# Retuning the two-layer interleave: a shorter lag of layer 1 behind layer 0, and new lead times for its q/k ring loads

A Trainium2 kernel in raw Bass, reviewed for correctness before it was run.

## The reference

~~~python
import numpy as np
import jax
import jax.numpy as jnp
def _softmax(x, axis=-1):
    return jax.nn.softmax(x, axis=axis)
def _gelu(x):
    return jax.nn.gelu(x, approximate=True)
def _silu(x):
    return jax.nn.silu(x)
def _sigmoid(x):
    return jax.nn.sigmoid(x)
def _layernorm(x, axis=-1, eps=1e-05):
    m = jnp.mean(x, axis=axis, keepdims=True)
    v = jnp.var(x, axis=axis, keepdims=True)
    return (x - m) / jnp.sqrt(v + eps)
def _scatter_add(tgt, idx, src, axis=0):
    return tgt.at[idx].add(src)
def _segment_sum(src, seg, n):
    return jax.ops.segment_sum(src, seg, n)
kernel_name = 'mk_xattn_seq_d2_seqx_r4_21ef65'
def setup_inputs(seed: int=0):
    np.random.seed(seed)
    _w = jnp.asarray
    def _rec_inputs():
        import jax
        import jax.numpy as jnp
        _rk = jax.random.key(seed)
        x = -0.000719 + 1.001 * jax.random.normal(jax.random.fold_in(_rk, 1), (4, 512, 320), jnp.float32)
        _lenS = 512 - jax.random.randint(jax.random.fold_in(_rk, 7), (4,), 0, max(1, 512 // 4) + 1, jnp.int32)
        _lenS2 = 1024 - jax.random.randint(jax.random.fold_in(_rk, 8), (4,), 0, max(1, 1024 // 4) + 1, jnp.int32)
        _ctx_2048P = jax.random.normal(jax.random.fold_in(_rk, 11), (4, 16, 512), jnp.float32)
        _ctx_2048c = jax.random.dirichlet(jax.random.fold_in(_rk, 511), 0.3 * jnp.ones((16,), jnp.float32), (4, 1024))
        _ctx_2048t = jnp.einsum('bsk,bkd->bsd', _ctx_2048c, _ctx_2048P)
        _ctx_2048t = _ctx_2048t * jax.lax.rsqrt(jnp.mean(jnp.square(_ctx_2048t)) + 1e-12) * 0.953939
        ctx_2048 = 0.00257118 + 0.99863 * (_ctx_2048t + 0.3 * jax.random.normal(jax.random.fold_in(_rk, 611), (4, 1024, 512), jnp.float32))
        fside_S_0 = jax.random.uniform(jax.random.fold_in(_rk, 12), (512,), jnp.float32, 0.0, 0.999706)
        return (x, ctx_2048, fside_S_0)
    x, ctx_2048, fside_S_0 = _rec_inputs()
    def _L0_xattn_setup():
        import jax, jax.numpy as jnp
        import numpy as np
        HEADS = 20
        NUM_TOKENS = 4
        IP_SCALE = 1.0
        SEM_SCALE = 0.5
        RESCALE = 1.0
        EPS = 1e-12
        def _l2norm(x, axis=-1):
            n = jnp.sqrt(jnp.sum(x * x, axis=axis, keepdims=True))
            return x / jnp.maximum(n, EPS)
        key = jax.random.key(seed)
        ks = jax.random.split(key, 10)
        B, S, C = (2, 256, 320)
        T, E = (81, 512)
        inp = {'hidden_states': jax.random.normal(ks[0], (B, S, C), jnp.float32), 'encoder_hidden_states': jax.random.normal(ks[1], (B, T, E), jnp.float32), 'spatial_mask': jax.random.uniform(ks[2], (S,), jnp.float32), 'W_q': jax.random.normal(ks[3], (C, C), jnp.float32) * C ** (-0.5), 'W_k': jax.random.normal(ks[4], (E, C), jnp.float32) * E ** (-0.5), 'W_v': jax.random.normal(ks[5], (E, C), jnp.float32) * E ** (-0.5), 'W_k_ip': jax.random.normal(ks[6], (E, C), jnp.float32) * E ** (-0.5), 'W_v_ip': jax.random.normal(ks[7], (E, C), jnp.float32) * E ** (-0.5), 'W_out': jax.random.normal(ks[8], (C, C), jnp.float32) * C ** (-0.5), 'b_out': jnp.zeros((C,), jnp.float32)}
        return inp
    _L0_xattn_all = _L0_xattn_setup()
    _L0_xattn_in = {k: v for k, v in _L0_xattn_all.items() if k in ('W_q', 'W_k', 'W_v', 'W_k_ip', 'W_v_ip', 'W_out', 'b_out')}
    del _L0_xattn_all
    def _L1_xattn_setup():
        import jax, jax.numpy as jnp
        import numpy as np
        NUM_HEADS = 20
        TEXT_LEN = 77
        IP_SCALE = 1.0
        def _attend(q, k, v, sm_scale):
            scores = jnp.einsum('bhsd,bhld->bhsl', q, k) * sm_scale
            probs = jax.nn.softmax(scores, axis=-1)
            return jnp.einsum('bhsl,bhld->bhsd', probs, v)
        def _split_heads(x, h):
            b, s, c = x.shape
            return x.reshape(b, s, h, c // h).transpose(0, 2, 1, 3)
        def _merge_heads(x):
            b, h, s, d = x.shape
            return x.transpose(0, 2, 1, 3).reshape(b, s, h * d)
        key = jax.random.key(seed)
        ks = jax.random.split(key, 8)
        B, S, C, CC, L = (8, 1024, 320, 512, TEXT_LEN + 4)
        sd_q = 1.0 / np.sqrt(C)
        sd_kv = 1.0 / np.sqrt(CC)
        return {'hidden_states': jax.random.normal(ks[0], (B, S, C), jnp.float32), 'encoder_hidden_states': jax.random.normal(ks[1], (B, L, CC), jnp.float32), 'Wq': jax.random.normal(ks[2], (C, C), jnp.float32) * sd_q, 'Wk': jax.random.normal(ks[3], (C, CC), jnp.float32) * sd_kv, 'Wv': jax.random.normal(ks[4], (C, CC), jnp.float32) * sd_kv, 'Wk_ip': jax.random.normal(ks[5], (C, CC), jnp.float32) * sd_kv, 'Wv_ip': jax.random.normal(ks[6], (C, CC), jnp.float32) * sd_kv, 'Wo': jax.random.normal(ks[7], (C, C), jnp.float32) * sd_q, 'bo': jnp.zeros((C,), jnp.float32)}
    _L1_xattn_all = _L1_xattn_setup()
    _L1_xattn_in = {k: v for k, v in _L1_xattn_all.items() if k in ('Wq', 'Wk', 'Wv', 'Wk_ip', 'Wv_ip', 'Wo', 'bo')}
    del _L1_xattn_all
    return {'x': x, 'ctx_2048': ctx_2048, 'fside_S_0': fside_S_0, 'L0_xattn_W_q': _L0_xattn_in['W_q'], 'L0_xattn_W_k': _L0_xattn_in['W_k'], 'L0_xattn_W_v': _L0_xattn_in['W_v'], 'L0_xattn_W_k_ip': _L0_xattn_in['W_k_ip'], 'L0_xattn_W_v_ip': _L0_xattn_in['W_v_ip'], 'L0_xattn_W_out': _L0_xattn_in['W_out'], 'L0_xattn_b_out': _L0_xattn_in['b_out'], 'L1_xattn_Wq': _L1_xattn_in['Wq'], 'L1_xattn_Wk': _L1_xattn_in['Wk'], 'L1_xattn_Wv': _L1_xattn_in['Wv'], 'L1_xattn_Wk_ip': _L1_xattn_in['Wk_ip'], 'L1_xattn_Wv_ip': _L1_xattn_in['Wv_ip'], 'L1_xattn_Wo': _L1_xattn_in['Wo'], 'L1_xattn_bo': _L1_xattn_in['bo']}
def reference(x, ctx_2048, fside_S_0, L0_xattn_W_q, L0_xattn_W_k, L0_xattn_W_v, L0_xattn_W_k_ip, L0_xattn_W_v_ip, L0_xattn_W_out, L0_xattn_b_out, L1_xattn_Wq, L1_xattn_Wk, L1_xattn_Wv, L1_xattn_Wk_ip, L1_xattn_Wv_ip, L1_xattn_Wo, L1_xattn_bo):
    import jax
    import jax.numpy as jnp
    def _L0_xattn_ref(hidden_states, encoder_hidden_states, spatial_mask, W_q, W_k, W_v, W_k_ip, W_v_ip, W_out, b_out):
        import jax, jax.numpy as jnp
        import numpy as np
        HEADS = 20
        NUM_TOKENS = 4
        IP_SCALE = 1.0
        SEM_SCALE = 0.5
        RESCALE = 1.0
        EPS = 1e-12
        def _l2norm(x, axis=-1):
            n = jnp.sqrt(jnp.sum(x * x, axis=axis, keepdims=True))
            return x / jnp.maximum(n, EPS)
        B, S, C = hidden_states.shape
        H = HEADS
        Dh = C // H
        attn_scale = Dh ** (-0.5)
        residual = hidden_states
        text_ehs = encoder_hidden_states[:, :-NUM_TOKENS]
        ip_ehs = encoder_hidden_states[:, -NUM_TOKENS:]
        def heads(x):
            return x.reshape(B, -1, H, Dh).transpose(0, 2, 1, 3)
        q = heads(hidden_states @ W_q)
        k_t = heads(text_ehs @ W_k)
        v_t = heads(text_ehs @ W_v)
        scores_t = jnp.einsum('bhsd,bhtd->bhst', q, k_t) * attn_scale
        probs_t = jax.nn.softmax(scores_t, axis=-1)
        text_out = jnp.einsum('bhst,bhtd->bhsd', probs_t, v_t)
        text_out = text_out.transpose(0, 2, 1, 3).reshape(B, S, C)
        k_ip = heads(ip_ehs @ W_k_ip)
        v_ip = heads(ip_ehs @ W_v_ip)
        attn_scores = jnp.einsum('bhsd,bhnd->bhsn', q, k_ip) * attn_scale
        qsem = jnp.einsum('bhst,bte->bhse', probs_t, text_ehs)
        qsem = _l2norm(qsem)
        ip_n = _l2norm(ip_ehs)
        sem = jnp.einsum('bhse,bne->bhsn', qsem, ip_n)
        sem = jax.lax.stop_gradient(sem)
        fused = attn_scores + SEM_SCALE * sem
        probs_ip = jax.nn.softmax(fused, axis=-1)
        probs_ip = probs_ip * spatial_mask[None, None, :, None]
        ip_out = jnp.einsum('bhsn,bhnd->bhsd', probs_ip, v_ip)
        ip_out = ip_out.transpose(0, 2, 1, 3).reshape(B, S, C)
        out = text_out + IP_SCALE * ip_out
        out = out @ W_out + b_out
        out = out + residual
        return out / RESCALE
    def _L1_xattn_ref(hidden_states, encoder_hidden_states, Wq, Wk, Wv, Wk_ip, Wv_ip, Wo, bo):
        import jax, jax.numpy as jnp
        import numpy as np
        NUM_HEADS = 20
        TEXT_LEN = 77
        IP_SCALE = 1.0
        def _attend(q, k, v, sm_scale):
            scores = jnp.einsum('bhsd,bhld->bhsl', q, k) * sm_scale
            probs = jax.nn.softmax(scores, axis=-1)
            return jnp.einsum('bhsl,bhld->bhsd', probs, v)
        def _split_heads(x, h):
            b, s, c = x.shape
            return x.reshape(b, s, h, c // h).transpose(0, 2, 1, 3)
        def _merge_heads(x):
            b, h, s, d = x.shape
            return x.transpose(0, 2, 1, 3).reshape(b, s, h * d)
        residual = hidden_states
        B, S, C = hidden_states.shape
        H = NUM_HEADS
        D = C // H
        sm_scale = 1.0 / jnp.sqrt(jnp.asarray(D, hidden_states.dtype))
        text = encoder_hidden_states[:, :TEXT_LEN, :]
        ip = encoder_hidden_states[:, TEXT_LEN:, :]
        q = _split_heads(hidden_states @ Wq.T, H)
        k = _split_heads(text @ Wk.T, H)
        v = _split_heads(text @ Wv.T, H)
        out_text = _merge_heads(_attend(q, k, v, sm_scale))
        k_ip = _split_heads(ip @ Wk_ip.T, H)
        v_ip = _split_heads(ip @ Wv_ip.T, H)
        out_ip = _merge_heads(_attend(q, k_ip, v_ip, sm_scale))
        out = out_text + IP_SCALE * out_ip
        out = out @ Wo.T + bo
        return out + residual
    x = _L0_xattn_ref(x, ctx_2048, fside_S_0, L0_xattn_W_q, L0_xattn_W_k, L0_xattn_W_v, L0_xattn_W_k_ip, L0_xattn_W_v_ip, L0_xattn_W_out, L0_xattn_b_out)
    x = _L1_xattn_ref(x, ctx_2048, L1_xattn_Wq, L1_xattn_Wk, L1_xattn_Wv, L1_xattn_Wk_ip, L1_xattn_Wv_ip, L1_xattn_Wo, L1_xattn_bo)
    return x
_drawn_inputs = setup_inputs
def setup_inputs(seed=0):
    import zlib
    import numpy as np
    out = dict(_drawn_inputs(seed))
    spreads = {'L0_xattn_b_out': (0.0, 0.1), 'L1_xattn_bo': (0.0, 0.1)}
    factors = {}
    for name, (base, spread) in spreads.items():
        noise = np.random.default_rng([zlib.crc32(name.encode()), seed]).standard_normal(out[name].shape)
        drawn = base * np.exp(spread * noise) if base else spread * noise
        out[name] = jnp.asarray(drawn.astype(out[name].dtype))
    for name, factor in factors.items():
        out[name] = (out[name] * factor).astype(out[name].dtype)
    return out
~~~

## The kernel before

This version passed the check below.

Parts that the change does not touch are left out, as marked.

~~~python
import math
from collections import Counter, deque
from contextlib import ExitStack
import concourse.bass as bass
from concourse import mybir
ALU = mybir.AluOpType
ACT = mybir.ActivationFunctionType
F32 = mybir.dt.float32
F32R = mybir.dt.float32r
BF16 = mybir.dt.bfloat16
AX_X = mybir.AxisListType.X
P = 128
HEADS = 20
GROUP = 2
RING = 5
EPS = 1e-12
LOWEST = -3.0e38
SEM_SCALE = 0.5
LAG_UNITS = 124
WINDOW = 4
PRODUCTS = 6
IP, TEXT1 = 4, 77
KEY_EDGE = (IP, TEXT1)
Q_RUNS = ((0, 3, 0), (3, 5, 1), (5, 6, 2))
K_RUNS = ((0, 3), (3, 5), (5, 6))
VH = 22
VCOLS = 2 * VH
SEG = 256
V_SLOTS = 2
V1 = 33
CTX_COL = 17
SUM_COL = (16, 32)
P_SLOTS = 4
E_SLOTS = 3
SPACING = 2
BACKLOG = 5
MAX_SPAN = {"lead": (8, 4), "woven": (12, 9), "tail": (8, 14)}
ROWS_BEHIND = {"lead": 1, "woven": 3, "tail": 6}
BATCHES, PARTS = 4, 2
B, SQ, D, E, T = BATCHES * PARTS, 512 // PARTS, 320, 512, 1024
DH = D // HEADS
SCALE = float(DH) ** -0.5
NM = -(-D // P)
NE = E // P
NT = T // P
ST = SQ // P
HS = HEADS * ST
NG = HEADS // GROUP
MW = [min(P, D - P * m) for m in range(NM)]
UNITS = [(layer, b) for layer in range(2) for b in range(B)]
UNIT_KEYS = 2
NU = NT // UNIT_KEYS
LAST = 2 * B - 1
BY_BLOCKS = (LAST - 1, LAST)
BLOCKS = [(P * m // DH, (P * m + MW[m]) // DH) for m in range(NM)]
PER_GROUP = GROUP * NU
HI_TILE, LO_TILE = (0, 1, 4), (2, 3)
WEIGHTS = ("wq0", "wo0", "wq1", "wo1")
def unit_sequence():
    groups, number, units = [], {}, []
    total = B * NG * PER_GROUP
    def add(layer, i):
        k, r = divmod(i, PER_GROUP)
        x = (layer * B + k // NG, k % NG)
        if x not in number:
            number[x] = len(groups)
            groups.append(x)
        units.append((number[x], x[0], x[1] * GROUP + r // NU, r % NU))
    for i in range(total + LAG_UNITS):
        if i < total:
            add(0, i)
        if i >= LAG_UNITS:
            add(1, i - LAG_UNITS)
    return groups, units
class Pause:
    def __init__(self, count):
        self.count = count
class Order:
    def __init__(self):
        self.steps, self.count, self.nth = [], Counter(), {}
        self.job, self.bank, self.bank_turn, self.before = {}, {}, {}, {}
        self.banks = deque(["spare", "score1", "av0", "acc0", "acc1", "acc2", "acc3"])
        self.latest_job = dict.fromkeys(self.banks, -1)
        self.note = {}
    def add(self, *step):
        self.steps.append(step)
        self.nth[step] = self.count[step[0]]
        self.count[step[0]] += 1
    def open_job(self, *key):
        self.banks.rotate(-1)
        bank = self.banks[0]
        self.job[key] = len(self.job)
        self.bank[key] = bank
        self.before[key] = self.latest_job[bank]
        self.latest_job[bank] = self.job[key]
        return self.job[key]
def plan():
    o = Order()
    seq, chunks = unit_sequence()
    place = {x: i for i, x in enumerate(seq)}
    groups = len(seq)
    start_of, end_of = {}, {}
    for n, (g, _, _, _) in enumerate(chunks):
        start_of.setdefault(g, n)
        end_of[g] = n + 1
    upper = [n for n in range(len(chunks)) if UNITS[chunks[n][1]][0] == 0]
    next_upper = dict(zip(upper, upper[1:]))
    tail = upper[-1] + 1
    woven = upper[LAG_UNITS]
    windows = [upper[i] for i in range(0, len(upper), WINDOW)] + list(range(tail, len(chunks), WINDOW))
    window_at = {n: w for w, n in enumerate(windows)}
    def window_of(n):
        return max(w for w, at in enumerate(windows) if at <= n)
    def phase(n):
        return "lead" if n < woven else "woven" if n < tail else "tail"
    now = [0]
    later, urgent, topq, bgq, current = deque(), deque(), deque(), deque(), []
    done = dict(part=[0, 0], splits=0, vst=0, xout=[0] * NM, ctx=-1, x_in=-1, w=-1)
    pieces, slot_no = deque(), [0]
    def put_off(*steps):
        for step in steps:
            pieces.append((slot_no[0] + 2, step))
    def drain():
        while pieces:
            o.add(*pieces.popleft()[1])
    def settle():
        while later:
            later.popleft()[1]()
    def split(u, m, key):
        settle()
        i = done["splits"]
        done["splits"] += 1
        o.add("split", u, m, key, i)
        def first():
            o.add("split_hi", u, m, key, i)
        later.append((now[0] + 1, first))
        def lower():
            o.add("lower", u, m, key, i)
            done["part"][i % 2] += 1
            o.note[{"edge": "k"}.get(key[0], key[0]) + "_split", u, m] = tuple(done["part"])
        later.append((now[0] + (2 if phase(now[0]) == "lead" else 3), lower))
    def project_q(u):
        def x_loads():
            o.note["x_loads", u] = tuple(done["xout"])
            o.add("x_loads", u)
        def x_split():
            o.note["x_split", u] = done["x_in"]
            o.add("x_split", u)
            put_off(*[("x_split_lo", u, i) for i in range(2)])
        def q_task(m):
            def go():
                drain()
                job = o.open_job("q", u, m)
                for k in range(NM):
                    o.add("q", u, m, k)
                    if k < NM - 1:
                        yield
                done["x_in"] = job
                split(u, m, ("q", u, m))
            return go
        q = [(NM, q_task(m)) for m in range(NM)]
        if UNITS[u][0] == 0:
            return [x_loads, Pause(2), x_split, Pause(1)] + q
        first, second = close(u - B)
        return first + second + [lambda: None, x_split, Pause(1)] + q
    def weights(name):
        def loads():
            o.add("w_loads", name)
        def split():
            o.add("w_split", name)
            put_off(*[("w_split_lo", name, i) for i in range(2)])
        return [loads, Pause(2), split, drain]
    def project_kv(u):
        layer = UNITS[u][0]
        def loads():
            o.note["kv_loads", u] = max(done["w"], done["ctx"])
            o.add("kv_loads", u)
            if u == B:
                o.add("edge_loads", u)
        tasks = [loads, Pause(3)]
        def k_task(m, half):
            def go():
                job = o.open_job("k", u, m, half)
                for k in range(NE):
                    o.add("k", u, m, half, k)
                    if k < NE - 1:
                        yield
                done["w"] = done["ctx"] = job
                split(u, m, ("k", u, m, half))
            return go
        def edge_task(m):
            def go():
                job = o.open_job("edge", u, m)
                for k in range(NE):
                    o.add("edge", u, m, k)
                    if k < NE - 1:
                        yield
                done["w"] = done["ctx"] = job
                split(u, m, ("edge", u, m))
            return go
        for m in range(NM):
            edge = [(NE, edge_task(m))] if UNITS[u][1] == 0 else []
            tasks += [(NE, k_task(m, 0))] + edge + [(NE, k_task(m, 1))]
        def ip_squares():
            o.add("ip_squares", u)
        def ip_norm():
            o.open_job("ip_norm", u)
            o.add("ip_norm", u)
        def ip_values():
            done["w"] = done["ctx"] = o.open_job("ip_values", u)
            o.add("ip_values", u)
        def ip_scale():
            o.note["ip_scale", u] = done["w"]
            o.add("ip_scale", u)
        def v_loads():
            o.note["v_loads", u] = done["w"]
            o.add("v_loads", u)
        tasks += [v_loads, Pause(2)]
        if layer == 0:
            tasks += [ip_squares, ip_norm, ip_values, ip_scale]
        def v_task(blk):
            def go():
                job = o.open_job("v", u, blk)
                for k in range(NE):
                    if k == NE - 1:
                        drain()
                    o.add("v", u, blk, k)
                    if k < NE - 1:
                        yield
                if u == 0:
                    o.add("v_hi", u, blk)
                    o.add("v_rest", u, blk)
                    if blk:
                        o.add("v_first", blk - 1)
                else:
                    put_off(("v_hi", u, blk), ("v_rest", u, blk))
                done["w"] = done["ctx"] = job
                done["vst"] += 1
                o.note["v_done", u] = done["vst"]
            return go
        tasks += [(NE, v_task(blk)) for blk in range(NT if layer == 0 else NT + 1)]
        return tasks
    def load_qk(g):
        o.add("load_qk", g)
    def load_v(g):
        drain()
        o.add("load_v", g)
    def maxima(g):
        def half_task(j, st, half):
            def go():
                o.open_job("max", g, j, st, half)
                o.add("max", g, j, st, half)
            return go
        def rows_task():
            if ("neg_parts", g) not in o.nth:
                settle()
            o.open_job("max_rows", g)
            o.add("max_rows", g)
            rows_done.add(g)
        def neg_task():
            o.add("neg", g)
            if g < 1:
                o.add("neg_parts", g)
                first_rows.append(rows_task)
            else:
                later.append((now[0] + 1, lambda: o.add("neg_parts", g)))
                urgent.append((min(now[0] + ROWS_BEHIND[phase(start_of[g])], max(now[0] + 1, start_of[g] - 5)), rows_task))
        return [half_task(j, st, half) for j in range(GROUP) for st in range(ST) for half in range(2)] + [neg_task]
    def close(u):
        layer, b = UNITS[u]
        def fuse():
            drain()
            o.add("fuse_root", u)
        def fuse_exp(i):
            def go():
                o.add("fuse_exp", u, i)
            return go
        def fuse_probs(i):
            def go():
                o.add("fuse_probs", u, i)
            return go
        def idle():
            pass
        fusing = [fuse, idle] + [fuse_exp(i) for i in range(4)] + [idle] + [fuse_probs(i) for i in range(3)]
        def probs_rows():
            o.open_job("probs_rows", u)
            o.add("probs_rows", u)
        tasks = [drain]
        if layer == 0:
            tasks.append(probs_rows)
        def turn(m):
            def go():
                o.open_job("turn", u, m)
                steps = ST + 1 if layer == 0 else 1
                for k in range(steps):
                    o.add("turn", u, m, k)
                    if k < steps - 1:
                        yield
            return go
        def residual(m):
            o.add("residual", u, m)
        tasks += [lambda m=m: residual(m) for m in range(NM)]
        tasks += [(ST + 1 if layer == 0 else 1, turn(m)) for m in range(NM)]
        def finish(m):
            def go():
                drain()
                o.open_job("finish", u, m)
                for k in range(NM):
                    o.add("finish", u, m, k)
                    if k < NM - 1:
                        yield
                done["xout"][m] += 1
            return go
        tasks += [(NM, finish(m)) for m in range(NM)]
        return (fusing if layer == 0 else []) + [Pause(1)], tasks
    def run_step():
        if current:
            if next(current[0], "end") == "end":
                current.clear()
            return
        if urgent and urgent[0][0] <= now[0]:
            task = urgent.popleft()[1]
        elif topq or bgq:
            task = (topq or bgq).popleft()
            task = task[1] if isinstance(task, tuple) else task
        else:
            return
        run = task()
        if run is not None:
            current.append(run)
            run_step()
    def run_all(*tasks):
        bgq.extend(tasks)
        while topq or bgq or current:
            run_step()
    def steps_of(tasks):
        return sum(t[0] if isinstance(t, tuple) else 1 for t in tasks if not isinstance(t, Pause))
    rows_done, first_rows = set(), []
    load_at, load_v_at = {}, {}
    for g, (u, gi) in enumerate(seq):
        if g >= RING:
            done_at = end_of[g - RING] - (1 if end_of[g - RING] < woven else 2)
            at = max(done_at, start_of[g] - (25 if g < RING + 12 else 28 if start_of[g] < tail else 36))
            load_at.setdefault(max(at, start_of[place[(u, 0)]] - (12 if u == LAST else 14)) if u in (B, LAST) else at, []).append(g)
        layer = UNITS[u][0]
        mine = [x for x in range(groups) if UNITS[seq[x][0]][0] == layer]
        i = mine.index(g)
        if i >= 2 or layer == 1:
            load_v_at.setdefault(max(end_of[mine[i - 2]] if i >= 2 else 0, start_of[g] - 24), []).append(g)
    for g in range(4, RING):
        load_at.setdefault(start_of[g] - 20, []).append(g)
    loads_from = {g: n for n, x in load_at.items() for g in x}
    def due_of(u):
        return window_of(loads_from[place[(u, 0)]]) - (u < 2 * B - 1)
    def turn_head(u, h):
        if h == 0:
            drain()
        o.open_job("turn_head", u, h)
        o.add("turn_head", u, h)
    x_loads, _, x_split, _, *first_q = project_q(0)
    wq_loads, _, wq_split, _ = weights("wq0")
    kv_loads, _, *first_kv = project_kv(0)
    first_k, first_v_loads, first_v = first_kv[:3 * NM], first_kv[3 * NM], first_kv[3 * NM + 2:]
    wq_loads()
    x_loads()
    o.add("row_const")
    wq_split()
    x_split()
    drain()
    kv_loads()
    first_v_loads()
    o.add("edge_loads", 0)
    o.add("row_scr")
    o.add("constants")
    for c in range(4):
        o.add("fetch", 0, c)
    ip_squares, ip_norm, ip_values, ip_scale, *first_v = first_v
    run_all(first_q[0], ip_squares, first_k[0], ip_norm, first_k[2])
    o.add("tokens", 0, 0)
    run_all(ip_scale, first_k[1])
    o.add("tokens", 0, 1)
    o.add("fetch", 0, 4)
    run_all(ip_values)
    settle()
    o.add("tokens", 0, 2)
    o.add("fetch", 0, 5)
    o.add("constant_parts")
    o.add("fetch", 0, 6)
    top = deque(maxima(0))
    for blk, v_task in enumerate(first_v):
        run_all(v_task)
        if blk + 3 < NT:
            o.add("tokens", 0, blk + 3)
        if blk in (0, 2):
            load_qk(blk // 2)
        if blk == 0:
            o.add("fetch", 0, 7)
        if blk >= NT // 2:
            run_all(*[top.popleft() for _ in range(min(3, len(top)))])
    run_all(*first_rows)
    o.add("v_first", NT - 1)
    jobs, under_way = [], {}
    def add_job(tasks, deadline, side="q"):
        jobs.append([deadline, deque(tasks), side, 0])
    blocks_seen = []
    def last_block(m):
        if ("finish", LAST - 1, NM - 1, NM - 1) not in o.nth:
            urgent.append((now[0] + 4, lambda: last_block(m)))
            return
        put_off(*[("combine_block", LAST, m, i) for i in range(4)])
        blocks_seen.append(m)
        if blocks_seen != list(range(m + 1)):
            raise RuntimeError(blocks_seen)
        if m < NM - 1:
            urgent.append((now[0] + 7, lambda: last_turn(m)))
    def last_turn(m):
        drain()
        o.open_job("turn", LAST, m)
        o.add("turn", LAST, m, 0)
        if m == NM - 2:
            for x in range(NM):
                o.add("residual", LAST, x)
    def last_close():
        o.open_job("turn", LAST, NM - 1)
        for m in range(NM):
            o.open_job("finish", LAST, m)
        for m in range(NM):
            for k in range(NM - 1):
                o.add("finish", LAST, m, k)
        drain()
        o.add("turn", LAST, NM - 1, 0)
        for m in range(NM):
            o.add("finish", LAST, m, NM - 1)
    def last_chain():
        u = B - 1
        tasks = [t for t in project_q(LAST) if not isinstance(t, Pause)]
        root, exps, (ask, total, probs), rows = tasks[0], tasks[2:6], tasks[7:10], tasks[11]
        (res0, res1, res2), turns, finishes = tasks[12:15], tasks[15:18], tasks[18:21]
        x_split, q = tasks[22], tasks[23:]
        def combine(i):
            o.add("combine", u, i)
        def several(*tasks):
            def go():
                for task in tasks:
                    task()
            return go
        places = [(0, several(lambda: combine(0), root, *exps[0:2])), (1, several(*exps[2:4])),
                  (2, several(lambda: combine(1), ask)), (3, several(lambda: combine(2), total)), (4, probs),
                  (5, several(res0, res1, res2)), (6, rows)]
        places += [(7 + m, turns[m]) for m in range(NM)] + [(10 + m, finishes[m]) for m in range(NM)]
        places += [(14, x_split)] + [(16 + m, q[m]) for m in range(NM)]
        for at, task in reversed(places):
            top_agenda.setdefault(now[0] + 2 + at, []).insert(0, task)
    def unit_done(u):
        layer, b = UNITS[u]
        if u == LAST:
            last_block(NM - 1)
            return
        if u in BY_BLOCKS:
            put_off(*[("combine_block", u, NM - 1, i) for i in range(3)], *[("combine_sum", u, st) for st in range(ST)])
        else:
            put_off(*[("combine", u, i) for i in range(3 if layer == 0 else 7)])
        if layer == 0:
            add_job(project_q(B + b), due_of(B + b))
            if b + 2 < B:
                add_job(project_q(b + 2), due_of(b + 2))
            if b % PARTS == 1 and b + 3 < B:
                add_job(project_kv(b + 3), due_of(b + 3), "kv")
            if b % PARTS == 0 and b + 2 < B:
                add_job(project_kv(B + b + 2), due_of(B + b + 2), "kv")
        else:
            first, second = close(u)
            if u < LAST - 1:
                add_job(first + second, window_of(start_of[place[(u, 0)]] + 16 * PER_GROUP * NG // PER_GROUP))
            else:
                add_job(first + second, window_of(start_of[place[(LAST, 0)]] + 24))
    def last_group(deadline, tasks):
        return deadline - sum(t.count for t in tasks if isinstance(t, Pause))
    def job_tasks(g):
        weight = [{"lead": 16, "woven": 20, "tail": 4}[phase(n)] for n in windows]
        total, rate = 0, 0
        for d, tasks, _, ready in sorted(jobs, key=lambda x: x[0]):
            total += steps_of(tasks)
            rate = max(rate, total / sum(weight[g:max(last_group(d, tasks), g + 1)]))
        quota = math.ceil(rate * weight[g])
        out = []
        while True:
            first = {}
            for x in sorted(jobs, key=lambda x: x[0]):
                first.setdefault(x[2], under_way.get(x[2], x))
            open_jobs = [x for x in first.values() if x[3] <= g]
            if not open_jobs or quota <= 0 and min(last_group(x[0], x[1]) for x in open_jobs) > g:
                return out
            job = min(open_jobs, key=lambda x: last_group(x[0], x[1]))
            under_way[job[2]] = job
            t = job[1].popleft()
            if isinstance(t, Pause):
                job[3] = g + t.count
                continue
            out.append(t)
            quota -= steps_of([t])
            if not job[1]:
                jobs.remove(job)
                del under_way[job[2]]
    bank_ended = {}
    for m in range(1, NM):
        first = window_of(loads_from.get(m * P // (GROUP * DH), 0))
        add_job([first_q[m]], first)
        add_job(first_k[3 * m:3 * m + 3], first, "kv")
    add_job([t for name in WEIGHTS[1:] for t in weights(name)], 12, "w")
    add_job(project_q(1), due_of(1))
    add_job(project_kv(B), due_of(B), "kv")
    add_job(project_kv(PARTS), due_of(PARTS), "kv")
    agenda, top_agenda, latest_at = {}, {}, {}
    for g in range(1, groups):
        span, margin = MAX_SPAN[phase(start_of[g])]
        last_at = start_of[g] - (11 if start_of[g] >= tail and seq[g][0] == LAST - 1 else margin)
        if seq[g] == (2 * B - 1, 0):
            last_at = start_of[g] - 7
        else:
            last_at = max(last_at, min(latest_at.get(UNITS[seq[g][0]][0], 0) + 7, start_of[g] - 7))
        first_at = max(last_at - span, loads_from.get(g, -4) + 4, latest_at.get(UNITS[seq[g][0]][0], 0))
        latest_at[UNITS[seq[g][0]][0]] = last_at
        tasks = maxima(g)
        for i, t in enumerate(tasks):
            at = first_at + (last_at - first_at) * i // (len(tasks) - 1)
            top_agenda.setdefault(max(at, 0), []).append(t)
    scored, lowered = [-1], [-1]
    def score_to(n):
# ... lines 530 to 542 left out
    def rows_of(n):
# ... lines 544 to 548 left out
        if u in BY_BLOCKS and h + 1 in [end for _, end in BLOCKS[:-1]]:
            m = [end for _, end in BLOCKS].index(h + 1)
            if u == LAST:
                urgent.append((n + 5, lambda: last_block(m)))
            else:
# ... lines 554 to 556 left out
    def hook(limit):
# ... lines 558 to 562 left out
        for _ in range(limit):
            if not current:
                due = bool(urgent and urgent[0][0] <= now[0])
                if not due and not topq and not bgq:
                    return
                if slot_no[0] < bank_ended.get(o.banks[-1], -SPACING) + SPACING and len(topq) + len(bgq) + due < BACKLOG:
                    return
            jobs_so_far = len(o.job)
# ... lines 571 to 573 left out
    def load_due(n):
        for g in load_at.get(n, ()):
            u, gi = seq[g]
            m = gi * GROUP * DH // P
# ... lines 578 to 587 left out
            load_qk(g)
        for g in load_v_at.get(n, ()):
            load_v(g)
    forced = []
# ... lines 592 to 597 left out
    for n, (g, u, h, c) in enumerate(chunks):
# ... lines 599 to 608 left out
        if n in window_at:
            w = window_at[n]
            end = windows[w + 1] if w + 1 < len(windows) else len(chunks)
            mine = job_tasks(w)
            size, at = max(steps_of(mine), 1), 0
            for t in mine:
                agenda.setdefault(min(n + (end - n) * at // size, end - 1), []).append(t)
                at += steps_of([t])
        topq.extend(top_agenda.pop(n, ()))
        bgq.extend(agenda.pop(n, ()))
        if n:
            rows_of(n - 1)
        if layer == 0:
            o.note["head", n] = dict(o.latest_job)
            following = next_upper.get(n, n + 2)
            score_to(following)
            for k in range(2):
# ... lines 626 to 684 left out
def cross_attention_pair(nc, a, out):
# ... lines 686 to 702 left out
    for n, name in enumerate(score_name):
        score_before[n] = latest_score.get(name, -1)
        latest_score[name] = n
    out_name, out_before, latest_out = {}, {}, {}
    for n, (g, u, h, c) in enumerate(chunks):
        if UNITS[u][0] == 1 and c == 0:
            name = "acc0" if n >= tail and h % 2 else "av0"
            out_name[u, h], out_before[u, h] = name, latest_out.get(name)
            latest_out[name] = (u, h)
    rows_out = {}
# ... lines 713 to 716 left out
    with ctx:
        def sb(name, shape, dt=F32):
            return ctx.enter_context(nc.sbuf_tensor(name, shape, dt))
        def psum(name):
            return ctx.enter_context(nc.psum_tensor(name, [P, 512], F32))
        def sem(name):
            return ctx.enter_context(nc.semaphore(name))
        def scratch(name, shape, dt):
            return nc.dram_tensor(name, shape, dt, kind="Internal").ap()
# ... lines 726 to 755 left out
        MR = GROUP * ST
# ... lines 757 to 783 left out
        FUSED, TURNED = HS * IP, NM * SQ
# ... lines 785 to 790 left out
        acc_all = ctx.enter_context(nc.psum_tensor("acc", [P, 4, 512], F32))
# ... lines 792 to 865 left out
        for s in o.steps:
            if s[0] in ("turn_head", "values"):
                comb_here[s] = base
            if s[0] == "combine":
                comb_base.setdefault(s[1], base)
                base += 2 if s[2] == 0 else 1
            elif s[0] == "combine_block":
                comb_base.setdefault(s[1:3], base)
                base += 2 if s[3] == 0 else 1
                comb_done[s[1:3]] = base
# ... lines 876 to 886 left out
        for s in o.steps:
            kind = s[0]
            if kind == "residual":
                close_nth.setdefault(s[1], len(close_nth))
                x_split_done[s] = splits_seen
            elif kind == "x_loads":
# ... lines 893 to 932 left out
        def queries_of(u):
            at = SQ * (UNITS[u][1] % PARTS)
            return slice(at, at + SQ)
        COMBINED = (4, 8)
        HALF = P - MW[NM - 1]
# ... lines 938 to 955 left out
        free_before_load, v_free, v_turn = {}, {}, {}
        place = {x: i for i, x in enumerate(seq)}
        end_of = {g: n + 1 for n, (g, _, _, _) in enumerate(chunks)}
        for g, (u, gi) in enumerate(seq):
            free_before_load[g] = end_of[g - RING] if g >= RING else 0
            v_turn[g] = UNITS[u][1] * NG + gi
            if v_turn[g] >= 2:
                v_free[g] = end_of[place[(u, gi - 2) if gi >= 2 else (u - 1, NG + gi - 2)]]
        def stage(i):
            return v_more[:, i % 2] if i < NT and i % 4 < 2 else v_stage[:, i % 2]
# ... lines 966 to 980 left out
        def _(e):
# ... lines 982 to 993 left out
            for s in o.steps:
# ... lines 995 to 1201 left out
                elif kind == "turn":
# ... lines 1203 to 1206 left out
                    if k == 0:
                        e.wait_ge(s_comb, comb_done[u, m if u == LAST else NM - 1] if u in BY_BLOCKS else comb_base[u] + COMBINED[layer])
                        if layer == 0:
                            e.wait_ge(*out_of_psum[job["probs_rows", u]])
# ... lines 1211 to 1224 left out
                elif kind == "finish":
                    _, u, m, k = s
                    layer, w, key = UNITS[u][0], MW[m], ("finish", u, m)
                    if u == LAST and m == 0:
                        e.wait_ge(*out_of_psum[job["turn", u, k]])
                    if k == 0:
                        if u < LAST:
                            e.wait_ge(*out_of_psum[job["turn", u, NM - 1]])
                        e.wait_ge(s_wlo, 2 * w_nth[f"wo{layer}"] + 2)
# ... lines 1234 to 1252 left out
        def _(e):
            sq_count = 0
            for s in o.steps:
# ... lines 1256 to 1268 left out
                elif kind == "mix":
                    n, s2, k = s[1:]
                    g, u, h, r = chunks[n]
                    if r == NU - 1 and k == 1:
# ... lines 1273 to 1275 left out
                        else:
                            e.wait_ge(s_main, n + 1)
                        at = 0 if h % GROUP == 0 else SEG
                        if sq_count >= 4:
                            e.wait_ge(s_values, sq_count - 3)
                        e.activation(val_raw[:, sq_count % 4, :], acc[2 * s2 + v_turn[g] % 2][:, at:at + VCOLS], ACT.Copy).then_inc(s_copied, 1)
                        if sq_count:
                            e.wait_ge(s_sq, sq_count)
# ... lines 1284 to 1332 left out
                elif kind == "v_first":
# ... lines 1334 to 1337 left out
                    for j in range(GROUP):
                        at = j * (VCOLS + SEG)
                        e.activation(tok_v[:, s[1], 0, at:at + VCOLS], stage(i).bitcast(F32)[:, j, :], ACT.Copy).then_inc(s_first_v, 1)
                elif kind == "l1_rows":
                    n = s[1]
# ... lines 1343 to 1362 left out
        def _(e):
            for x, rows in ((x_in[1], high_rows), (o_t[1], low_rows)):
                e.memset(x.bitcast(F32)[rows, NM - 1, :], 0.0).then_inc(s_pad, 1)
            for s in o.steps:
# ... lines 1367 to 1559 left out
                elif kind == "combine":
# ... lines 1561 to 1565 left out
                    ho = heads_out[layer][:, :, :, :].rearrange("p s h v -> p (s h) v")
                    at = attn[:].rearrange("p s h d -> p (s h) d")[:, half]
                    image = ho[:, half, DH:2 * DH] if layer else None
                    rs, rs2 = small[:, layer, :], small[:, 2, :]
# ... lines 1570 to 1577 left out
                    elif piece <= ST:
                        e.wait_ge(s_comb, i0 + 1)
                        e.tensor_tensor(at, ho[:, half, 0:DH], bc(rs[:, half], DH), ALU.mult).then_inc(s_comb, 1)
                    elif piece <= 2 * ST:
                        e.wait_ge(s_comb, i0 + 2)
                        e.tensor_tensor(image, image, bc(rs2[:, half], DH), ALU.mult).then_inc(s_comb, 1)
                    else:
                        e.wait_ge(s_comb, i0 + 2 * ST + 1 + st + 1)
                        e.tensor_tensor(at, at, image, ALU.add).then_inc(s_comb, 1)
                elif kind == "combine_block":
                    _, u, m, piece = s
                    h0, h1 = BLOCKS[m]
                    i0 = comb_base[u, m]
                    ho = heads_out[1][:, :, h0:h1, :]
                    at, image = attn[:, :, h0:h1, :], ho[:, :, :, DH:2 * DH]
                    sums = [small[:, i, :].rearrange("p (s h) -> p s h", s=ST)[:, :, h0:h1] for i in (1, 2)]
                    wide = [x.rearrange("p s (h o) -> p s h o", o=1).broadcast_to([P, ST, h1 - h0, DH]) for x in sums]
# ... lines 1595 to 1598 left out
                    elif piece == 1:
                        e.wait_ge(s_comb, i0 + 1)
                        text = ho[:, :, :, 0:DH]
                        e.tensor_tensor(at if u == LAST else text, text, wide[0], ALU.mult).then_inc(s_comb, 1)
                    elif piece == 2:
                        e.wait_ge(s_comb, i0 + 2)
                        e.tensor_tensor(image, image, wide[1], ALU.mult).then_inc(s_comb, 1)
                    else:
                        e.wait_ge(s_comb, i0 + 4)
                        e.tensor_tensor(at, at, image, ALU.add).then_inc(s_comb, 1)
                elif kind == "combine_sum":
                    _, u, st = s
# ... lines 1611 to 1736 left out
        def _(e):
            for s in o.steps:
# ... lines 1739 to 1816 left out
                elif kind == "v_rest":
                    _, u, blk = s
                    i = v_nth["v", u, blk]
                    at = blk if UNITS[u][0] == 0 or blk == 0 else (1 if blk == NT else blk + 1)
                    cols = VCOLS if UNITS[u][0] == 0 else V1
                    e.wait_ge(s_v2, i + 1)
                    e.wait_ge(s_v3, i + 1)
                    e.dma_start(v_scr[u // PARTS, at, :, :].rearrange("p (h v) -> p h v", v=VCOLS)[:, :, 0:cols],
                                stage(i).bitcast(F32)[:, :, 0:cols]).then_inc(s_vout[i % 4], 16)
                elif kind == "load_qk":
# ... lines 1827 to 1834 left out
                    if g == 0:
                        e.wait_ge(s_row_scr, 16)
                    at = slice(h0 * DH, (h0 + GROUP) * DH)
                    e.dma_start(k_ring[96:102, slot, :, :],
                                row_scr[:, layer, :].rearrange("p (o t) -> p o t", o=1).broadcast_to([6, GROUP, T])).then_inc(s_qk[slot], 16)
                    e.dma_start(k_ring[0:96, slot, :, :],
                                k_scr[u // PARTS, at, :, :].rearrange("(h d) i t -> (d i) h t", d=DH)).then_inc(s_qk[slot], 16)
                    e.dma_start(q_ring[0:96, slot, :, :],
                                q_scr[u, at, :, :].rearrange("(h d) i t -> (d i) h t", d=DH)).then_inc(s_qk[slot], 16)
                elif kind == "load_v":
                    g = s[1]
# ... lines 1846 to 1851 left out
                    for j in range(GROUP):
                        c0 = (h0 + j) * VCOLS
                        if layer == 0:
                            at = j * (VCOLS + SEG)
                            e.dma_start(tok_v.bitcast(F32)[:, :, turn % 2, at:at + VCOLS],
                                        v_scr[u // PARTS, 0:NT, :, c0:c0 + VCOLS].rearrange("b p v -> p b v")).then_inc(s_v0[turn % 2], 16)
                        else:
# ... lines 1859 to 1874 left out
                elif kind == "residual":
                    _, u, m = s
                    layer, b = UNITS[u]
                    w, nth_close = MW[m], close_nth[u]
                    e.wait_ge(s_comb, comb_done[u, 0 if u == LAST else NM - 1] if u in BY_BLOCKS else comb_base[u] + COMBINED[layer])
                    if nth_close:
                        e.wait_ge(s_xout[m], 16 * nth_close)
# ... lines 1882 to 1898 left out
def kernel(**inputs):
# ... lines 1900 to 1904 left out
    B, S, D = x.shape
    T = c.shape[1]
# ... lines 1907 to 1927 left out
    aps = {k: nc.dram_tensor(f"in_{k}", v.shape, F32, kind="ExternalInput").ap() for k, v in arrays.items()}
    out = nc.dram_tensor("out_T", (B, D, S), F32, kind="ExternalOutput").ap()
# ... lines 1930 to 1933 left out
~~~

## The change

The change starts layer 1 eight units sooner after layer 0, so that the woven phase begins earlier and the tail after layer 0 is shorter. Because a layer-1 unit now has fewer slots in which its input can be closed and projected, its q/k ring loads are held back. A table, `LOAD_AHEAD`, gives the earliest load before the unit's first chunk: 10 slots for the first layer-1 unit, 12 for the last and 18 for the rest. Everything else in the planner follows from these positions.

~~~diff
--- before.py
+++ after.py
@@ -15,9 +15,9 @@
 RING = 5
 EPS = 1e-12
 LOWEST = -3.0e38
 SEM_SCALE = 0.5
-LAG_UNITS = 124
+LAG_UNITS = 116
 WINDOW = 4
 PRODUCTS = 6
 IP, TEXT1 = 4, 77
 KEY_EDGE = (IP, TEXT1)
@@ -50,8 +50,9 @@
 UNITS = [(layer, b) for layer in range(2) for b in range(B)]
 UNIT_KEYS = 2
 NU = NT // UNIT_KEYS
 LAST = 2 * B - 1
+LOAD_AHEAD = {B: 10, LAST: 12}
 BY_BLOCKS = (LAST - 1, LAST)
 BLOCKS = [(P * m // DH, (P * m + MW[m]) // DH) for m in range(NM)]
 PER_GROUP = GROUP * NU
 HI_TILE, LO_TILE = (0, 1, 4), (2, 3)
@@ -340,9 +341,9 @@
     for g, (u, gi) in enumerate(seq):
         if g >= RING:
             done_at = end_of[g - RING] - (1 if end_of[g - RING] < woven else 2)
             at = max(done_at, start_of[g] - (25 if g < RING + 12 else 28 if start_of[g] < tail else 36))
-            load_at.setdefault(max(at, start_of[place[(u, 0)]] - (12 if u == LAST else 14)) if u in (B, LAST) else at, []).append(g)
+            load_at.setdefault(max(at, start_of[place[(u, 0)]] - LOAD_AHEAD.get(u, 18)) if u >= B else at, []).append(g)
         layer = UNITS[u][0]
         mine = [x for x in range(groups) if UNITS[seq[x][0]][0] == layer]
         i = mine.index(g)
         if i >= 2 or layer == 1:
~~~

## The check

The check is the build for the chip, then a run in the instruction-level simulator with its race detector on. The run must end, and the outputs must be finite and agree with the reference within bounds. The ways it can end:

A. it passes
B. a data race: two accesses to the same memory (SBUF, PSUM or DRAM) that nothing orders, a PSUM bank conflict among them
C. a semaphore race: a wait that different increments can meet, or an increment or clear that is not ordered with a wait and can change what the wait sees
D. deadlock or hang: instructions wait on each other for ever, whether the build finds the cycle, the simulator stops, or the run times out
E. NaN or inf turns up in an output or on the way
F. wrong values: finite, but they differ from the reference by more than the check allows
G. a read of memory that was never written or still holds another tile's data, or an access out of bounds
H. the build refuses the kernel: no space, an operand or instruction that the hardware rules do not allow, or a check of the builder such as low-precision accumulation
I. the chip stops the program with an error

## The review, before the run

**Lag arithmetic.** `PER_GROUP` is 8 and a layer has 640 units. 116 mod 8 is 4, as 124 mod 8 was, and both are multiples of `WINDOW`, so window and half-group alignment are kept. `woven` is 116, `tail` is 1163 and the total is still 1280 chunks. Layer-1 unit `b` starts at chunk 160b+117, except the last, which starts at 1200. Layer-0 unit `b` ends at 160b+42 (at 79 for b=0), so every unit's input still precedes its use.

**Last unit.** It starts at 1200 and layer 0 ends at 1162. `last_chain` places its last q task about 20 slots later, near 1184, and the load is at 1188. This is tight but plausible. Its maxima run from `first_at` 1192 to `last_at` 1193, in order.

**Middle units.** The load is at start−18, so `first_at` is at least start−14 against `last_at` start−9. Safe.

**Ring and V slots.** `free_before_load` and `v_free` are recomputed from `end_of`, and the load point keeps `max(done_at, ...)`. For group 15 (unit B, gi 0), group 10 ends at chunk 88, well before the load. Load order across slots was already non-monotone, and `s_qk[slot]` is per slot. Safe.

**PSUM banks.** `open_job` assigns banks and `before` from the order emitted, so bank turnover follows a permuted order.

**First layer-1 group: least trust.** Group 15 starts at 117.
- `load_at` is max(92, 117−10) = 107.
- Its phase is woven, so `MAX_SPAN` gives (12, 9) and `last_at` = 108. The `latest_at` term is only 7, because no layer-1 group came before.
- `first_at` = max(96, `loads_from` + 4 = 111, 0) = 111.

So `first_at` exceeds `last_at` by 3. In the old version the pair was 115 and 116.

The spreading line `first_at + (last_at - first_at) * i // (len(tasks) - 1)` now runs backwards over nine tasks:
- i=0 at 111
- i=1,2 at 110
- i=3,4,5 at 109
- i=6,7 and `neg_task` (i=8) at 108

`topq` is FIFO, so the emitted order is max(1,1,0), max(1,1,1), `neg`, and then the other six maxima. No shown line restores the order. `max_rows` follows `neg` through `urgent` at slot 111 or later and may also precede max(0,0,0).

**Consequences.** The engine bodies of `max` and `neg` are not shown, so the symptom depends on their waits:
- If the PE waits on `s_qk[slot]` only at the group's first half (0,0,0), then max(1,1,0) reads `q_ring` and `k_ring` one slot after `load_qk(15)` is issued. Nothing would order that read with the DMA writes: a data race.
- If `neg` runs on another engine than the reductions, the six late maxima overwrite cells that `neg` reads without order: also a race.
- If `neg` waits for all eight reductions and shares their in-order queue, it blocks the very instructions it awaits: a deadlock. `max_rows` on the PE could close a similar cycle.
- If `neg` waits only for the last half, (1,1,1), it reads older maxima or cells never written. Softmax cancels a row constant, so stale finite values could pass; a read of never-written layer-1 cells would be outcome G.

With the old value 14 the emitted order was right, so nothing shows that the engine code tolerates a permuted one. Unit B needs a lead of at least margin 9 + 4 = 13; 10 is too small.

**Numerics, shapes and layouts** are untouched.

Chances: A 0.24, B 0.33, C 0.03, D 0.24, E 0.04, F 0.03, G 0.06, H 0.02, I 0.01.

Forecast: B

## The result

The version failed with a data race.

~~~text
RaceCondition: Single-core race (core 0)
READ(k_ring) without proper synchronization with prior op WRITE(k_ring) that updates qk_ring_loaded0 to 176, but this READ only waited on qk_ring_loaded0 >= 144. The prior op is SDMA packets on HWDGE queue of SP (qSPDynamicHW) engines 0,1,2,3,4,5,6,7,8,9,10,11,12,13,14,15 (#282 on engine 0).
Prior Instruction I-54244 :  SP DMACopy out=[dt.bfloat16@k_ring_set:[[10240, 96], [1024, 2], [1, 1024]]] in=[dt.bfloat16@k_scr_set+7864320:[[1024, 96], [98304, 2], [1, 1024]]] queue=qSPDynamicHW mode=Copy oob_is_err=True cce_op=AluOpType.bypass single_packet=False ant_dge_precooked=True  update:S[qk_ring_loaded0]+=16
Current Instruction I-4097 :  PE Matmult wait:S[job_out_of_psum]>=169 out=[dt.float32@av0_set:[[512, 128], [1, 512]]] in=[dt.bfloat16@k_ring_set+1024:[[10240, 96], [1, 512]], dt.bfloat16@q_ring_set+384:[[2560, 96], [1, 128]]] start_tensor_calc=True stop_tensor_calc=True tile_size=(128, 128) tile_position=(0, 0)  update:S[job_in_psum]++1
~~~

## The repair

A later version passed the same check. Against the failing version:

~~~diff
--- before.py
+++ after.py
@@ -45,19 +45,19 @@
 NT = T // P
 ST = SQ // P
 HS = HEADS * ST
 NG = HEADS // GROUP
 MW = [min(P, D - P * m) for m in range(NM)]
 UNITS = [(layer, b) for layer in range(2) for b in range(B)]
 UNIT_KEYS = 2
 NU = NT // UNIT_KEYS
 LAST = 2 * B - 1
-LOAD_AHEAD = {B: 10, LAST: 12}
+LOAD_AHEAD = {B: 13, LAST: 12}
 BY_BLOCKS = (LAST - 1, LAST)
 BLOCKS = [(P * m // DH, (P * m + MW[m]) // DH) for m in range(NM)]
 PER_GROUP = GROUP * NU
 HI_TILE, LO_TILE = (0, 1, 4), (2, 3)
 WEIGHTS = ("wq0", "wo0", "wq1", "wo1")
 def unit_sequence():
     groups, number, units = [], {}, []
     total = B * NG * PER_GROUP
     def add(layer, i):
~~~

## Why

**The fault.** The new table entry `LOAD_AHEAD = {B: 10, LAST: 12}` makes the planner emit the maxima of the first layer-1 group out of order, the last ones first. The PE therefore reads the group's ring slot before the instruction that carries the wait for its load.

**Which group.**
- With `LAG_UNITS = 116`, layer-0 groups 0 to 14 are numbered before `add(1, 0)`. Group (B, 0) is therefore number 15, and its first chunk is 117.
- The tool's write has source offset 7864320 in `k_scr_set`. The head step is 98304 = 16·6·1024, so one set is 320·6·1024 = 1966080 elements and the offset is set 4, head 0. That is `u // PARTS` = 4, which fits unit B = 8, group 0.
- `load_qk` issues three DMAs of 16, so 48 per load. On ring slot 0 the groups 0, 5 and 10 bring the semaphore to 144. The fourth load's row, k and q DMAs bring it to 160, 176 and 192. The message names 176, which is the k DMA, and a reader that has waited only for 144, which is group 10's load.

**The order of events.**
- Group 10 ends at 88, so `done_at` is 87 and the load falls at max(92, 117 − 10) = 107.
- `first_at` is 107 + 4 = 111, while `last_at` is 117 − 9 = 108.
- `first_at + (last_at - first_at) * i // (len(tasks) - 1)` then runs backwards. Task 0 goes to 111, tasks 1 and 2 to 110, tasks 3 to 5 to 109, and tasks 6, 7 and `neg` to 108.

Task 6 is (j, st, half) = (1, 1, 0). The failing matmul reads `k_ring_set+1024`, which is slot 0, j = 1, half 0, and `q_ring_set+384`, which is 256 + 128, so j = 1, st = 1. It is exactly the task moved to the front.

Its own wait is only on `job_out_of_psum`. The PE's wait for the fourth load had not yet been met in its stream. That fits a wait placed at the group's first half, (0, 0, 0), but the lines that place it are left out.

**The repair.** The only change is `B: 10` to `B: 13`. The load moves to 104, `first_at` becomes 108 and equals `last_at`. All nine tasks fall in slot 108 and are appended in list order, so (0, 0, 0) comes first again.

This restores the order of wait and read and does not merely quiet the check. It meets the bound exactly: margin 9 plus 4. Nothing was added to refuse `first_at > last_at`, so another lag or lead can bring the fault back.

Loads at 104 and 107 both lie in the window that starts at 104, so `due_of(B)` is unchanged.

`LAG_UNITS = 116`, the 12 for `LAST` and the default of 18 remain in the passing version, so none of them alone is the fault. The old lead of 14 with lag 124 gave 115 and 116, in order.

**Not settled.** The run stopped at this race. What the early `neg` would have done next, whether a second race, a hang or a wrong maximum, is not run.

## On a chip

Yes, harm is possible: the PE could read slot 0 while it still holds group 10's keys or only part of the new ones, since the DMA page of the Trainium skill says that only the full semaphore count means all the data has landed. That could give wrong row maxima for the first layer-1 group. How far these would move the output is not shown.

## The review in hindsight

The review found the fault and chose the right letter. The deciding step was to put numbers on the pair for the first layer-1 group: "`first_at` exceeds `last_at` by 3". From there it listed the reversed tasks and said that a late wait at (0,0,0) would leave the reads unordered with `load_qk(15)`. It also gave the bound "at least margin 9 + 4 = 13", which is the value in the repair.

The forecast stayed at 0.33 because the engine body of `max` is left out, which is fair. The printed `load_qk` lines would still have allowed one more step. Three increments of 16 per load put group 10's load at 144 and group 15's k write at 176, the two numbers in the message.

One line has a small flaw. For the middle units it says "`first_at` is at least start−14 against `last_at` start−9. Safe." Safety needs an upper bound, so the other terms of the `max` had to be counted. In the woven steady state group g − 5 ends at about start − 26, so `done_at` is near start − 28 and the lead of 18 does decide. The conclusion holds, and the repaired version passed.

## What to carry to other kernels

When a change retunes lead times in a planner, compute the earliest and the latest slot for every group, the first of each unit above all, and check that the earliest does not exceed the latest. Integer interpolation over an inverted interval, as in this planner, raises no error and silently puts later tasks in earlier slots. Where one wait covers several reads, that order is part of the synchronisation, so a reordered plan can put reads before their wait.
